# A change to a kernel

A Trainium2 kernel in raw Bass. Each change is traced through the code before it is run; then its result is given, and at the end why.

## The inputs

The reference program's inputs, by name, type and shape:

~~~text
x: float32 [16, 56, 128]
ctx_1024: float32 [16, 1500, 128]
L0_attn_Wqk_t: float32 [128, 128]
L0_attn_Wv_t: float32 [128, 128]
L0_attn_Wo_t: float32 [128, 128]
L0_attn_tau_t: float32 [16, 1, 1]
L0_attn_Wqk_c: float32 [128, 128]
L0_attn_Wv_c: float32 [128, 128]
L0_attn_Wo_c: float32 [128, 128]
L0_attn_tau_c: float32 [8, 1, 1]
L0_attn_ln1_w: float32 [128]
L0_attn_ln1_b: float32 [128]
L0_attn_ln2_w: float32 [128]
L0_attn_ln2_b: float32 [128]
L0_attn_gamma1: float32 [128]
L0_attn_gamma2: float32 [128]
L0_xattn_wq: float32 [128, 128]
L0_xattn_bq: float32 [128]
L0_xattn_wk: float32 [128, 128]
L0_xattn_bk: float32 [128]
L0_xattn_wv: float32 [128, 128]
L0_xattn_bv: float32 [128]
L0_xattn_wo: float32 [128, 128]
L0_xattn_bo: float32 [128]
L0_ffn_gate_w: float32 [8, 128]
L0_ffn_wg: float32 [8, 512, 128]
L0_ffn_wu: float32 [8, 512, 128]
L0_ffn_wd: float32 [8, 128, 512]
~~~

## The kernel

This version passes the check below. Parts that the changes do not touch are left out, as marked.

~~~python
from contextlib import ExitStack
import numpy as np
import concourse.bass as bass
from concourse import mybir
F32 = mybir.dt.float32
F32R = mybir.dt.float32r
ALU = mybir.AluOpType
ACT = mybir.ActivationFunctionType
AX = mybir.AxisListType
B, N, D, S = 16, 56, 128, 1500
H, DH = 16, 8
CH, CD = 8, 16
E, I = 8, 512
EPS = 1e-5
PAIRS = B // 2
PITCH = 64
HQ = H * N
HALF = HQ // 2
KT, KR = 12, S // 12
KC = 3
KW = S // KC
# ... lines 22 to 27 left out
MATS = ["Wqk_t", "Wv_t", "Wo_t", "Wqk_c", "Wv_c", "Wo_c", "wq", "wk", "wv", "wo0", "wo1", "wo2", "wo3"]
ROWS = ["gamma1", "gamma2", "bv", "bo"]
COLS = ["ln1_w", "ln1_b", "ln2_w", "ln2_b", "bq", "bk", "tau_t", "tau_c"]
class Steps:
    def __init__(self, engine, sem):
        self.engine, self.sem, self.base, self.n = engine, sem, 0, 0
    def mark(self, instruction):
        instruction.then_inc(self.sem, 1)
        self.n += 1
    def wait(self):
        self.engine.wait_ge(self.sem, self.base + self.n)
    def again(self, engine):
        self.engine = engine
# ... lines 41 to 47 left out
def shape_constants():
    row = np.arange(128)
    ident = np.eye(128)
    head = (row[:, None] // DH == np.arange(H)[None, :]) * 1.0
# ... lines 52 to 57 left out
    before = np.broadcast_to((np.arange(E)[None, :] < np.arange(E)[:, None]) * 1.0, (128, E, E)).reshape(128, -1)
# ... lines 59 to 65 left out
    return np.concatenate(lots, axis=1), at
def build(nc, x_in, ctx_in, mats_in, rows_in, cols_in, gate_in, consts_in, const_at, wgu_in, wd_in, out):
    ctx = ExitStack()
    with ctx:
        def sb(name, shape, dt=F32):
            return ctx.enter_context(nc.sbuf_tensor(name, shape, dt))
        def sem(name):
            return ctx.enter_context(nc.semaphore(name))
        PS = ctx.enter_context(nc.psum_tensor("PS", [128, 8, 512], F32))
        X = sb("X", [128, PAIRS, D])
# ... lines 76 to 80 left out
        MAT = {n: mats[:, k, :] for k, n in enumerate(MATS)}
        ROW = {n: rows[:, k, :] for k, n in enumerate(ROWS)}
        COL = {n: cols[:, k:k + 1] for k, n in enumerate(COLS)}
        C = {n: consts[:, a:a + w] for n, (a, w) in const_at.items()}
# ... lines 85 to 88 left out
        T = sb("T", [128, PAIRS * 128])
# ... lines 90 to 100 left out
        def layernorm(dve, step, number, src, dst):
# ... lines 102 to 104 left out
            step.wait()
# ... lines 106 to 127 left out
        def later(n, first):
            return not isinstance(n, int) or n >= first
# ... lines 130 to 139 left out
        k_ready = sem("k_ready")
# ... lines 141 to 157 left out
        def project_values(pe, b, j, u, c, bank=MISC):
            if c == 0:
                pe.wait_ge(ctx_loaded[j], 16 * (u + 1))
            for t in range(4):
                k0 = KR * (4 * c + t)
                last = nc.tensor.matmul(bank[0:KR, 128 * t:128 * t + 128], ctxT[:, j, k0:k0 + KR], MAT["wv"],
                                        start=True, stop=True)
            last.then_inc(v_projected, 1)
        def read_keys(act, b, j, u, c):
            if c == 0:
                if later(b, 2):
                    act.wait_ge(stack_loaded[j], 16 * STACK_DMAS * u)
                    act.wait_ge(max_scored, QT7 * KC * (b - 1))
            if later(b, 1):
                act.wait_ge(k_lo_ready, KC * (b - 1) + c + 1)
            act.wait_ge(k_projected, KC * b + c + 1)
            k = slice(KW * c, KW * c + KW)
            nc.scalar.activation(k_hi[:, j, k], MISC[:, 0:KW], ACT.Identity, bias=COL["bk"])
            nc.scalar.activation(k_full[:, k], MISC[:, 0:KW], ACT.Identity, bias=COL["bk"]
                                 ).then_inc(k_ready, 1)
        def lower_keys(pool, b, j, u):
            if later(b, 2):
                pool.wait_ge(stack_loaded[j], 16 * STACK_DMAS * u)
            for c in range(KC):
                pool.wait_ge(k_ready, KC * b + c + 1)
                k = slice(KW * c, KW * c + KW)
                nc.gpsimd.tensor_tensor(k_lo[:, j, k], k_full[:, k], k_hi[:, j, k].bitcast(F32), ALU.subtract
                                        ).then_inc(k_lo_ready, 1)
        def read_values(dve, b, j, c, bank=MISC):
            dve.wait_ge(v_projected, KC * b + c + 1)
            if c == 0 and later(b, 2):
                dve.wait_ge(pv_done, KT * (b - 1))
            nc.vector.tensor_tensor(
                values[:, j, 4 * c:4 * c + 4, :, 0:2 * DH],
                bank[0:KR, :].rearrange("p (t g d) -> p t g d", t=4, g=H // 2),
                ROW["bv"][0:KR].rearrange("p (g d) -> p g d", g=H // 2).unsqueeze(1)
                .broadcast_to([KR, 4, H // 2, 2 * DH]), ALU.add).then_inc(v_ready, 1)
        s1 = ExitStack()
        def sb1(name, shape, dt=F32):
            return s1.enter_context(nc.sbuf_tensor(name, shape, dt))
        with s1:
            Z = sb1("Z", [128, PAIRS, D])
            Y = sb1("Y", [128, PAIRS, D])
            qkT = sb1("qkT", [128, PAIRS * 128])
            v_all = sb1("v_all", [N, B, D])
            coef = sb1("coef", [128, 3])
            scaled = sb1("scaled", [128, PAIRS * 128])
            squared = sb1("squared", [128, PAIRS * 128])
            qk_pair = sb1("qk_pair", [128, 2, 128])
            v_pair = sb1("v_pair", [N, 2, 2, D])
            q_block = sb1("q_block", [128, 2, 2, HQ])
            q_square = sb1("q_square", [128, 2, 2, HQ])
            row_max = sb1("row_max", [128, 2, H])
            row_sum = sb1("row_sum", [128, 2, H])
            probs = sb1("probs", [128, 2, HQ])
            probsT = sb1("probsT", [N, 2, H, 128])
# ... lines 214 to 222 stand in the diff
            y_ready = sem("y_ready")
            y_turned = sem("y_turned")
            y_copied = sem("y_copied")
            coef_ready = sem("coef_ready")
# ... lines 227 to 243 left out
            turned = sem("turned")
            turned_copied = [sem("turned_copied_0"), sem("turned_copied_1")]
            pv1_done = sem("pv1_done")
            pv1_copied = sem("pv1_copied")
# ... lines 248 to 255 stand in the diff
            gram_shifted = sem("gram_shifted")
            gram_exp = sem("gram_exp")
            gram_ready = sem("gram_ready")
            mixed = sem("mixed")
# ... lines 260 to 262 left out
            TURN = PS[0:N, 4:6, :]
            HEADS = PS[:, 6, :]
            OUT1 = PS[:, 7, 0:D]
            def batch_block(src, p, e):
                v = src[:, :].rearrange("q (b n) -> q b n", n=PITCH)
# ... lines 268 to 273 stand in the diff
                def _(sp):
                    sp.dma_start(X[:, :, :], x_in).then_inc(x_loaded, 16)
                    sp.dma_start(consts[:, :], consts_in).then_inc(consts_loaded, 16)
                    sp.dma_start(cols[:, :], cols_in).then_inc(consts_loaded, 16)
# ... lines 278 to 283 left out
                def _(pool):
# ... lines 285 to 289 left out
                    def blocks(p, j):
                        if later(p, 2):
                            pool.wait_ge(logits_done, p - 1)
                        nc.gpsimd.tensor_tensor(by_head(q_block[:, j, 0, :]), batch_block(scaled, p, 0), HEAD_MASK, ALU.mult)
                        for e in range(2):
                            last = nc.gpsimd.tensor_tensor(by_head(q_square[:, j, e, :]), batch_block(squared, p, e),
                                                           HEAD_MASK, ALU.mult)
                        last.then_inc(blocks_pool, 1)
                    for p in range(3):
                        blocks(p, p % 2)
                    def turn(p, j, u):
# ... lines 301 to 306 stand in the diff
                    nc.gpsimd.memset(values[:, :, :, :, :], 1.0).then_inc(cleared, 1)
                    lower_keys(pool, 1, 1, 0)
                @block.scalar
                def _(act):
                    act.wait_ge(consts_loaded, 48)
                    for c in range(2):
                        act.wait_ge(y_turned, c + 1)
                        nc.scalar.activation(T[:, c * 512:(c + 1) * 512], PS[:, c, :], ACT.Identity,
                                             bias=COL["ln1_b"], scale=COL["ln1_w"]).then_inc(y_copied, 1)
                    for c in range(2):
                        act.wait_ge(qk_projected, c + 1)
                        nc.scalar.copy(qkT[:, c * 512:(c + 1) * 512], PS[:, 2 + c, :]).then_inc(qk_read, 1)
                    act.wait_ge(qk_read, 2)
                    def copy_qk(p, j):
                        if later(p, 2):
                            act.wait_ge(logits_done, p - 1)
                        nc.scalar.copy(qk_pair[:, j, :], qkT[:, bass.ts(p, 128)]).then_inc(qk_copied, 1)
                    def copy_v(p, j):
                        nc.scalar.copy(v_pair[:, j, :, :], v_all[:, bass.ts(p, 2), :]).then_inc(v_copied, 1)
                    def exp(p, j):
                        act.wait_ge(shifted_ready, p + 1)
                        nc.scalar.activation(probs[:, j, :], probs[:, j, :], ACT.Exp).then_inc(exp_ready, 1)
                    copy_qk(0, 0)
                    copy_qk(1, 1)
                    for c in range(4):
                        act.wait_ge(v1_projected, c + 1)
                        nc.scalar.copy(v_all[:, 4 * c:4 * c + 4, :],
                                       PS[0:N, 4 + c, :].rearrange("p (b d) -> p b d", b=4)).then_inc(v_all_ready, 1)
# ... lines 335 to 338 left out
                    def turn(p, j, u):
                        if exists(p + 2, PAIRS):
                            copy_qk(p + 2, j)
                        for a in range(2):
                            act.wait_ge(turned, 2 * p + a + 1)
                            nc.scalar.copy(probsT[:, j, 8 * a:8 * a + 8, :], TURN.rearrange("p a (h n) -> p (a h) n", h=4)
# ... lines 345 to 348 left out
                        nc.scalar.copy(heads_out[:, j, :, :], HEADS.rearrange("p (e n) -> p e n", e=2)
                                       ).then_inc(pv1_copied, 1)
                        if exists(p + 2, PAIRS):
                            copy_v(p + 2, j)
                    pipelined(act, turn, PAIRS)
                    for c in range(KC):
# ... lines 355 to 375 stand in the diff
                                       PS[:, 2 * c:2 * c + 2, :].rearrange("p a (b d) -> p (a b) d", b=4)
                                       ).then_inc(mixed_copied, 1)
                @block.vector
                def _(dve):
# ... lines 380 to 382 left out
                    step.mark(layernorm(dve, step, 0, X, Z))
                    step.wait()
                    layernorm(dve, step, 1, Z, Y).then_inc(y_ready, 1)
# ... lines 386 to 392 stand in the diff
                    nc.vector.tensor_scalar(scaled[:, :], qkT[:, :], coef[:, 0:1], None, ALU.mult)
                    nc.vector.scalar_tensor_tensor(squared[:, :], qkT[:, :], coef[:, 1:2], qkT[:, :], ALU.mult, ALU.mult
                                                   ).then_inc(scaled_ready, 1)
                    def blocks(p, j):
                        if later(p, 2):
                            dve.wait_ge(logits_done, p - 1)
                        nc.vector.tensor_tensor(by_head(q_block[:, j, 1, :]), batch_block(scaled, p, 1), HEAD_MASK, ALU.mult
# ... lines 400 to 402 left out
                    def shift(p, j):
                        dve.wait_ge(logits_done, p + 1)
                        for a in range(2):
                            last = nc.vector.tensor_reduce(out=row_max[:, j, 8 * a:8 * a + 8], in_=logit_half(j, a),
                                                           axis=AX.X, op=ALU.max)
                        last.then_inc(max_done, 1)
                        dve.wait_ge(max_done, p + 1)
                        if later(p, 2):
                            dve.wait_ge(turned, 2 * (p - 1))
                        for a in range(2):
                            last = nc.vector.tensor_tensor(
                                by_head(probs[:, j, a * HALF:(a + 1) * HALF]), logit_half(j, a),
                                row_max[:, j, 8 * a:8 * a + 8].unsqueeze(2).broadcast_to([128, 8, N]), ALU.subtract)
                        last.then_inc(shifted_ready, 1)
                    def normalise(p, j):
                        dve.wait_ge(exp_ready, p + 1)
                        tile = by_head(probs[:, j, :])
                        nc.vector.tensor_reduce(out=row_sum[:, j, :], in_=tile, axis=AX.X, op=ALU.add).then_inc(sum_done, 1)
# ... lines 421 to 423 left out
                        nc.vector.tensor_tensor(tile, tile, row_sum[:, j, :].unsqueeze(2).broadcast_to([128, H, N]),
                                                ALU.mult).then_inc(probs_ready, 1)
                    nc.vector.tensor_copy(sel[:, 0, :], C["sel_hi"]).then_inc(out1_added, 1)
                    nc.vector.tensor_copy(sel[:, 1, :], C["sel_lo"])
                    nc.vector.tensor_copy(sel[:, 2, :], C["neg_ident"]).then_inc(sel_ready, 1)
                    dve.wait_ge(scaled_ready, 1)
                    for p in range(3):
                        blocks(p, p % 2)
                        if p == 0:
                            dve.wait_ge(weights_loaded, 32)
                            nc.vector.tensor_tensor(wo_scaled[:, 0, :], MAT["Wo_t"], ROW["gamma1"], ALU.mult)
                            step.mark(nc.vector.tensor_tensor(wo_scaled[:, 1, :], MAT["Wo_c"], ROW["gamma2"], ALU.mult))
                            step.wait()
                            for k in range(4):
                                last = nc.vector.tensor_scalar(wo_quarter[:, k, :], wo_scaled[:, 0, :],
                                                               C["quarter"][:, k:k + 1], None, ALU.mult)
# ... lines 440 to 442 left out
                    def add_heads(p):
                        dve.wait_ge(out1_done, p + 1)
                        nc.vector.tensor_tensor(Z[:, bass.ds(p, 1), :], Z[:, bass.ds(p, 1), :], OUT1.unsqueeze(1), ALU.add
                                                ).then_inc(out1_added, 1)
                    def turn(p, j, u):
# ... lines 448 to 451 left out
                        if later(p, 1):
                            add_heads(p - 1)
                        if exists(p + 1, PAIRS):
                            normalise(p + 1, 1 - j)
                    pipelined(dve, turn, PAIRS)
                    add_heads(PAIRS - 1)
# ... lines 458 to 469 stand in the diff
                        dve.wait_ge(gram_done, c + 1)
                        step.mark(nc.vector.scalar_tensor_tensor(
                            part, PS[:, 2 * c:2 * c + 2, :].rearrange("p a (b d) -> p (a b) d", b=4), coef[:, 2:3], mask,
                            ALU.mult, ALU.add))
                        step.wait()
                        step.mark(nc.vector.tensor_reduce(out=gmax[:, 8 * c:8 * c + 8], in_=part, axis=AX.X, op=ALU.max))
                        step.wait()
                        nc.vector.tensor_tensor(part, part, gmax[:, 8 * c:8 * c + 8].unsqueeze(2).broadcast_to([128, 8, D]),
                                                ALU.subtract).then_inc(gram_shifted, 1)
                    for c in range(2):
                        part, total = gram[:, 8 * c:8 * c + 8, :], gsum[:, 8 * c:8 * c + 8]
                        dve.wait_ge(gram_exp, c + 1)
                        step.mark(nc.vector.tensor_reduce(out=total, in_=part, axis=AX.X, op=ALU.add))
                        step.wait()
                        step.mark(nc.vector.reciprocal(total, total))
                        step.wait()
                        nc.vector.tensor_tensor(part, part, total.unsqueeze(2).broadcast_to([128, 8, D]), ALU.mult
# ... lines 487 to 490 left out
                    for c in range(2):
                        dve.wait_ge(outc_done, c + 1)
                        nc.vector.tensor_tensor(X[:, 4 * c:4 * c + 4, :], X[:, 4 * c:4 * c + 4, :],
# ... lines 494 to 498 left out
                def _(pe):
                    def turn_tokens():
                        for c in range(2):
                            for p in range(4):
                                last = nc.tensor.transpose(PS[:, c, 128 * p:128 * p + 128], Y[:, 4 * c + p, :], C["ident"])
# ... lines 504 to 508 left out
                    for c in range(2):
                        pe.wait_ge(y_copied, c + 1)
                        nc.tensor.matmul(PS[:, 2 + c, :], MAT["Wqk_t"], T[:, c * 512:(c + 1) * 512], start=True, stop=True
                                         ).then_inc(qk_projected, 1)
                    for b in range(B):
                        mm = nc.tensor.matmul(PS[0:N, 4 + b // 4, 128 * (b % 4):128 * (b % 4) + 128], Tb[:, b, 0:N],
                                              MAT["Wv_t"], start=True, stop=True)
                        if b % 4 == 3:
                            mm.then_inc(v1_projected, 1)
                    def logits(p, j, a, turned_half=False):
                        if a == 0:
# ... lines 520 to 522 left out
                            if later(p, 2):
                                pe.wait_ge(shifted_ready, p - 1)
                        for e in range(2):
                            nc.tensor.matmul(PS[PITCH * e:PITCH * e + PITCH, 2 * j + a, 0:HALF],
# ... lines 527 to 536 left out
                    def turn_probs(p, j, a):
                        for h in range(8):
                            last = nc.tensor.transpose(PS[0:N, 4 + h // 4, 128 * (h % 4):128 * (h % 4) + 128],
                                                       probs[:, j, (8 * a + h) * N:(8 * a + h + 1) * N], C["ident"])
                        last.then_inc(turned, 1)
                    def attend(p, j):
# ... lines 543 to 545 left out
                        for e in range(2):
                            for k in range(4):
                                last = nc.tensor.matmul(
                                    PS[32 * k:32 * k + 32, 6, 256 * e:256 * e + 256], v_pair[:, j, e, 32 * k:32 * k + 32],
                                    probsT[:, j, 4 * k:4 * k + 4, PITCH * e:PITCH * e + PITCH], start=True, stop=True)
                        last.then_inc(pv1_done, 1)
                    def project_heads(p, j):
# ... lines 553 to 556 left out
                        for k in range(4):
                            for e in range(2):
                                last = nc.tensor.matmul(PS[PITCH * e:PITCH * e + PITCH, 7, 0:D],
                                                        heads_out[:, j, e, PITCH * k:PITCH * k + PITCH], wo_quarter[:, k, :],
# ... lines 561 to 568 left out
                    def turn(p, j, u):
                        if later(p, 1):
# ... lines 571 to 582 left out
                    def first_keys(b):
                        for c in range(KC):
                            if b == 0 and c == 0:
                                pe.wait_ge(out1_added, PAIRS + 1)
                            else:
                                pe.wait_ge(k_ready, KC * b + c)
                            project_keys(pe, b, b, 0, c)
                    first_keys(0)
# ... lines 591 to 612 stand in the diff
                        project_values(pe, 0, 0, 0, c, (SPARE, MISC)[c])
                    for c in range(2):
                        pe.wait_ge(gram_ready, c + 1)
                        for g in range(8 * c, 8 * c + 8):
                            last = nc.tensor.matmul(PS[:, g // 4, 128 * (g % 4):128 * (g % 4) + 128], gram[:, g, :],
                                                    wo_scaled[:, 1, :], start=True, stop=True)
                        last.then_inc(mixed, 1)
                    pe.wait_ge(mixed_copied, 2)
                    pe.wait_ge(vc_ready, 2)
                    for c in range(2):
                        for p in range(4 * c, 4 * c + 4):
# ... lines 624 to 630 stand in the diff
        s2 = ExitStack()
        def sb2(name, shape, dt=F32):
            return s2.enter_context(nc.sbuf_tensor(name, shape, dt))
        with s2:
            MAX_SLOTS = [3, 2, 2, 2, 2, 2, 2, 2, 2, 2, 0, 0]
# ... lines 636 to 641 stand in the diff
            STACK_DMAS = 3 * GROUPS
            q_all = sb2("q_all", [128, B * PITCH])
            Y2 = q_all[:, :].rearrange("p (a d) -> p a d", a=PAIRS)
            q_hi = sb2("q_hi", [128, B * PITCH], F32R)
            q_lo = sb2("q_lo", [128, B * PITCH], F32R)
            k_stack = sb2("k_stack", [SHIFT_ROW + 1, 2, GROUPS, S], F32R)
            q_block_hi = sb2("q_block_hi", [128, 2, HQ], F32R)
            q_block_lo = sb2("q_block_lo", [128, 2, HQ], F32R)
            q_stack = sb2("q_stack", [128, 2, HQ], F32R)
            chunk_max = sb2("chunk_max", [128, QT7, KC])
            P = sb2("P", [KR, 3, HQ])
            ones_row = P[:, :, :].rearrange("p a n -> p (a n)")[0:1, 0:S]
            heads_sum = sb2("heads_sum", [128, 4 * N])
            heads_out2 = sb2("heads_out2", [128, 4 * N])
# ... lines 656 to 662 left out
            q_blocks = sem("q_blocks")
            q_selected = sem("q_selected")
            q_stacked = sem("q_stacked")
            max_taken = sem("max_taken")
# ... lines 667 to 675 left out
            OSUM = PS[:, 6, 0:4 * N]
            with nc.Block() as block:
                @block.sync
                def _(sp):
                    def load_stack(b, j):
                        if isinstance(b, int) and b < 2:
                            sp.wait_ge(k_lo_ready, KC * (b + 1))
# ... lines 683 to 694 left out
                    def period(b, j, u):
                        if exists(b + 2, B):
                            sp.wait_ge(cleared, 1)
                            sp.wait_ge(v_projected, KC * (b + 1))
                            load_ctx(sp, b + 2, j)
                        if exists(b + 1, B):
                            load_stack(b + 1, 1 - j)
                    pipelined(sp, period, B)
                @block.gpsimd
                def _(pool):
                    nc.gpsimd.memset(ones_row, 1.0).then_inc(ones_ready, 1)
                    layernorm_power(pool, 3)
# ... lines 707 to 716 stand in the diff
                    def period(b, j, u):
                        if exists(b + 2, B):
                            pool.wait_ge(q_selected, 2 * (b + 1))
                            blocks(b + 2, j)
                            lower_keys(pool, b + 2, j, u + 1)
                    pipelined(pool, period, B)
                @block.scalar
                def _(act):
                    for c in range(2):
                        act.wait_ge(y2_turned, c + 1)
                        nc.scalar.copy(T[:, c * 512:(c + 1) * 512], PS[:, c, :]).then_inc(y2_copied, 1)
                    def stack_queries(b, j, a):
                        if a == 0 and later(b, 2):
                            act.wait_ge(s_done, KT * (b - 1))
                        act.wait_ge(q_selected, 2 * b + a + 1)
                        nc.scalar.copy(q_stack[:, j, a * HALF:(a + 1) * HALF], MISC[:, 0:HALF]).then_inc(q_stacked, 1)
                    def exps(b, t):
                        act.wait_ge(s_done, KT * b + t + 1)
                        if later(b, 1) or t >= 3:
                            act.wait_ge(pv_done, KT * b + t - 2)
                        nc.scalar.activation(P[:, t % 3, :].rearrange("p (a n) -> p a n", a=2),
                                             PS[0:KR, 2 * (t % 2):2 * (t % 2) + 2, 0:HALF], ACT.Exp).then_inc(p_ready, 1)
                    def copy_sums(b):
                        act.wait_ge(pv_done, KT * (b + 1))
                        act.wait_ge(o_scaled, b + 1)
                        nc.scalar.copy(heads_sum[:, :], OSUM).then_inc(o_copied, 1)
                    for a in range(2):
                        stack_queries(0, 0, a)
                    def period(b, j, u):
                        for t in range(KT):
                            exps(b, t)
                            if exists(b + 2, B) and t in KEY_SLOTS:
                                read_keys(act, b + 2, j, u + 1, KEY_SLOTS.index(t))
                            if exists(b + 1, B) and t in STACK_SLOTS:
                                stack_queries(b + 1, 1 - j, STACK_SLOTS.index(t))
                            if t == 0 and later(b, 1):
                                copy_sums(b - 1)
                    pipelined(act, period, B)
                    copy_sums(B - 1)
                @block.vector
                def _(dve):
                    step = steps_of["dve"].again(dve)
                    layernorm(dve, step, 3, X, Y2).then_inc(y2_ready, 1)
                    dve.wait_ge(y2_ready, 1)
                    nc.vector.tensor_tensor(X[:, :, :], X[:, :, :], ROW["bo"].unsqueeze(1).broadcast_to([128, PAIRS, D]),
                                            ALU.add).then_inc(o_scaled, 1)
                    dve.wait_ge(q_projected, 2)
                    step.mark(nc.vector.tensor_scalar(q_all[:, :].rearrange("p (a n) -> p a n", a=2), PS[:, 2:4, :],
                                                      COL["bq"], DH ** -0.5, ALU.add, ALU.mult))
                    step.wait()
                    step.mark(nc.vector.tensor_copy(q_hi[:, :], q_all[:, :]))
                    step.wait()
                    nc.vector.tensor_tensor(q_lo[:, :], q_all[:, :], q_hi[:, :].bitcast(F32), ALU.subtract
                                            ).then_inc(q_split, 1)
# ... lines 771 to 777 stand in the diff
                        dve.wait_ge(max_taken, QT7 * KC * b + tiles.stop * KC)
                        if later(b, 1):
                            dve.wait_ge(q_selected, 2 * b)
                        nc.vector.tensor_reduce(out=max_col[:, tiles, SHIFT_ROW], in_=chunk_max[:, tiles, :], axis=AX.X,
                                                op=ALU.max).then_inc(max_ready, 1)
                    def take_chunks(b, j, chunks):
                        for n in chunks:
                            take_max(b, j, n)
                            for a in range(2):
                                if n == HALF_TILES[a].stop * KC - 1:
                                    join_max(b, a)
                    def invert(b, a):
                        half = slice(2 * N * a, 2 * N * a + 2 * N)
                        dve.wait_ge(den_done, b + 1)
                        nc.vector.reciprocal(heads_out2[:, half], MISC[:, half]).then_inc(den_inverted, 1)
                    def scale_heads(b):
                        dve.wait_ge(den_inverted, 2 * b + 2)
                        nc.vector.tensor_tensor(heads_out2[:, :], heads_out2[:, :], heads_sum[:, :], ALU.mult
                                                ).then_inc(o_scaled, 1)
                    def residual(b, j, u):
                        dve.wait_ge(out_done, b + 1)
                        r = slice(PITCH * j, PITCH * j + N)
                        nc.vector.tensor_tensor(X[r, bass.ds(u, 1), :], X[r, bass.ds(u, 1), :],
                                                MISC[r, 0:D].unsqueeze(1), ALU.add).then_inc(x2_ready, 1)
                    take_chunks(0, 0, range(QT7 * KC))
                    def period(b, j, u):
                        for t in range(KT):
                            first, rest = max_chunks(t)
                            if exists(b + 1, B):
# ... lines 807 to 809 left out
                            if later(b, 1):
# ... lines 811 to 816 left out
                            if exists(b + 1, B):
                                take_chunks(b + 1, 1 - j, rest)
                    pipelined(dve, period, B)
                    for a in range(2):
                        invert(B - 1, a)
                    scale_heads(B - 1)
                    residual(B - 1, 1, PAIRS - 1)
                @block.tensor
                def _(pe):
                    pe.wait_ge(y2_ready, 1)
                    for c in range(2):
                        for p in range(4):
                            last = nc.tensor.transpose(PS[:, c, 128 * p:128 * p + 128], Y2[:, 4 * c + p, :], C["ident"])
                        last.then_inc(y2_turned, 1)
                    for c in range(2):
                        pe.wait_ge(y2_copied, c + 1)
                        nc.tensor.matmul(PS[:, 2 + c, :], MAT["wq"], T[:, c * 512:(c + 1) * 512], start=True, stop=True
                                         ).then_inc(q_projected, 1)
                    released = [None]
                    def shared_bank(after):
                        if released[0]:
                            pe.wait_ge(*released[0])
# ... lines 839 to 852 stand in the diff
                        nc.tensor.matmul(MISC[:, 0:HALF], sel[:, 0, :], q_block_hi[:, j, cols_], start=True, stop=False)
                        c0, c1 = a * HALF, (a + 1) * HALF
                        for t in range(QT7):
# ... lines 856 to 861 left out
                    def scores(b, j, u, t):
# ... lines 863 to 865 left out
                        if later(b, 1) or t >= 2:
                            pe.wait_ge(p_ready, KT * b + t - 1)
                        if t == KT - 1 and exists(b + 2, B):
                            pe.wait_ge(k_lo_ready, KC * (b + 3))
                        for g in range(GROUPS):
                            o = g % 2 * GH * N
                            last = nc.tensor.matmul(PS[0:KR, 2 * (t % 2) + g // 2, o:o + GH * N],
                                                    k_stack[:, j, g, KR * t:KR * t + KR],
                                                    q_stack[0:SHIFT_ROW + 1, j, g * GH * N:(g + 1) * GH * N],
                                                    start=True, stop=True)
                        last.then_inc(s_done, 1)
                    def weigh(b, j, t):
                        pe.wait_ge(p_ready, KT * b + t + 1)
                        if t == 0:
                            if later(b, 1):
                                pe.wait_ge(o_copied, b)
                            pe.wait_ge(v_ready, KC * (b + 1))
                        for r in range(2):
                            for k in range(4):
                                g = 4 * r + k
                                last = nc.tensor.matmul(PS[32 * k:32 * k + 32, 6, 2 * N * r:2 * N * r + 2 * N],
                                                        values[:, j, t, g, :], P[:, t % 3, 2 * N * g:2 * N * g + 2 * N],
# ... lines 888 to 890 left out
                    def denominators(b):
                        pe.wait_ge(o_copied, b + 1)
                        shared_bank((den_inverted, 2 * b + 2))
                        nc.tensor.matmul(MISC[:, 0:4 * N], C["den"], heads_sum[:, :], start=True, stop=True
                                         ).then_inc(den_done, 1)
                    def project_out(b, j):
                        pe.wait_ge(o_scaled, b + 2)
                        shared_bank((x2_ready, b + 1))
                        for n in range(4):
                            last = nc.tensor.matmul(MISC[PITCH * j:PITCH * j + N, 0:D], heads_out2[:, N * n:N * n + N],
                                                    MAT[f"wo{n}"], start=(n == 0), stop=(n == 3))
                        last.then_inc(out_done, 1)
                    for n in range(QT7 * KC):
# ... lines 904 to 945 left out
        with s3:
# ... lines 947 to 991 left out
            with nc.Block() as block:
                @block.sync
                def _(sp):
# ... lines 995 to 1015 left out
                    sp.dma_start(out, X[:, :, :]).then_inc(stored, 16)
# ... lines 1017 to 1032 left out
                def _(act):
                    for c in range(2):
                        act.wait_ge(y3_turned, c + 1)
                        nc.scalar.copy(T_hi[:, 8 * c:8 * c + 8, :], PS[:, c, :].rearrange("p (b n) -> p b n", n=PITCH))
                        nc.scalar.copy(T[:, c * 512:(c + 1) * 512], PS[:, c, :]).then_inc(y3_copied, 1)
                    def round_weights(e, j, u):
# ... lines 1039 to 1041 left out
                        nc.scalar.copy(w_hi[:, j, :], w_gate_up[:, j, :]).then_inc(w_rounded, 1)
                    round_weights(0, 0, 0)
                    act.wait_ge(route_shifted, 1)
                    nc.scalar.activation(weight[:, :, :], weight[:, :, :], ACT.Exp).then_inc(route_exp, 1)
# ... lines 1046 to 1056 left out
                def _(dve):
                    step = steps_of["dve"].again(dve)
                    dve.wait_ge(x2_ready, B)
                    layernorm(dve, step, 4, X, Y3).then_inc(y3_ready, 1)
# ... lines 1061 to 1064 left out
                    step.wait()
# ... lines 1066 to 1070 left out
                    step.wait()
# ... lines 1072 to 1075 left out
                    step.wait()
                    step.mark(nc.vector.tensor_tensor(beats[:, :, :, :], beats[:, :, :, :], ties[:, :, :, :], ALU.add))
                    step.wait()
                    step.mark(nc.vector.tensor_reduce(out=rank[:, :, :], in_=beats[:, :, :, :], axis=AX.X, op=ALU.add))
                    step.wait()
# ... lines 1081 to 1083 left out
                    step.wait()
                    step.mark(nc.vector.tensor_reduce(out=weight_sum[:, :], in_=weight[:, :, :], axis=AX.X, op=ALU.add))
                    step.wait()
                    step.mark(nc.vector.reciprocal(weight_sum[:, :], weight_sum[:, :]))
                    step.wait()
                    step.mark(nc.vector.tensor_tensor(weight[:, :, :], weight[:, :, :],
                                                      weight_sum[:, :].unsqueeze(2).broadcast_to([128, PAIRS, E]), ALU.mult))
                    step.wait()
# ... lines 1092 to 1207 left out
~~~

## The check

Each version is built for the chip and then run in the instruction-level simulator with its race detector on. The run must end, and the outputs must be finite and agree with the reference within bounds. A version can fail by a data race, a semaphore race, a deadlock, NaN or inf, wrong values, a read of memory that it has not written, or a refusal by the build. The simulator fills memory that was never written with NaN and refuses most reads of bytes that still belong to an earlier tile.

## Change 1, to the kernel above

~~~diff
--- before.py
+++ after.py
@@ -214,9 +214,8 @@
             heads_out = sb1("heads_out", [128, 2, 2, 4 * PITCH])
             wo_quarter = sb1("wo_quarter", [128, 4, D])
             wo_scaled = sb1("wo_scaled", [128, 2, D])
-            qk2 = sb1("qk2", [128, PAIRS, D])
-            qk_c = sb1("qk_c", [128, PAIRS, D])
-            negsq_c = sb1("negsq_c", [128, PAIRS, D])
+            gram_left = sb1("gram_left", [128, B, D])
+            gram_right = sb1("gram_right", [128, B, D])
             gram = sb1("gram", [128, B, D])
             gmax = sb1("gmax", [128, B])
             gsum = sb1("gsum", [128, B])
@@ -248,8 +247,9 @@
             out1_done = sem("out1_done")
             out1_added = sem("out1_added")
             qkc_projected = sem("qkc_projected")
-            qkc_ready = sem("qkc_ready")
-            squares_c = sem("squares_c")
+            right_ready = sem("right_ready")
+            left_ready = sem("left_ready")
+            left_filled = sem("left_filled")
             vc_projected = sem("vc_projected")
             vc_ready = sem("vc_ready")
             gram_done = sem("gram_done")
@@ -268,6 +268,8 @@
                 return v[:, bass.ds(2 * p + e, 1), 0:N].broadcast_to([128, H, N])
             def by_head(tile):
                 return tile.rearrange("p (h n) -> p h n", n=N)
+            T2 = q_block[:, :, :, :].rearrange("p a e n -> p (a e n)")[:, 0:2 * B * PITCH].rearrange(
+                "p (b a n) -> p b a n", b=B, a=2)
             HEAD_MASK = C["head"].unsqueeze(2).broadcast_to([128, H, N])
             with nc.Block() as block:
                 @block.sync
@@ -301,6 +303,7 @@
                         if exists(p + 3, PAIRS):
                             blocks(p + 3, 1 - j)
                     pipelined(pool, turn, PAIRS)
+                    nc.gpsimd.memset(gram_left[:, :, :], -0.5).then_inc(left_filled, 1)
                     layernorm_power(pool, 2)
                     nc.gpsimd.memset(max_col[:, :, :].bitcast(F32), 0.0)
                     lower_keys(pool, 0, 0, 0)
@@ -355,21 +358,26 @@
                         read_keys(act, 0, 0, 0, c)
                     for c in range(2):
                         act.wait_ge(y_turned, c + 3)
-                        nc.scalar.activation(T[:, c * 512:(c + 1) * 512], PS[:, c, :], ACT.Identity,
-                                             bias=COL["ln2_b"], scale=COL["ln2_w"]).then_inc(y_copied, 1)
-                    for c in range(2):
+                        once = PS[:, c, :].rearrange("p (b n) -> p b n", n=PITCH).unsqueeze(2)
+                        nc.scalar.activation(T2[:, 8 * c:8 * c + 8, :, :], once.broadcast_to([128, B // 2, 2, PITCH]),
+                                             ACT.Identity, bias=COL["ln2_b"], scale=COL["ln2_w"]).then_inc(y_copied, 1)
+                    for c in range(4):
                         act.wait_ge(qkc_projected, c + 1)
-                        nc.scalar.copy(qk_c[:, 4 * c:4 * c + 4, :],
-                                       PS[:, 2 + c, :].rearrange("p (b d) -> p b d", b=4)).then_inc(qkc_ready, 1)
+                        r = slice(0, PITCH)
+                        nc.scalar.copy(gram_right[r, 4 * c:4 * c + 4, :], PS[r, 2 + c, :].rearrange("p (b d) -> p b d", b=4))
+                        r = slice(PITCH, 2 * PITCH)
+                        nc.scalar.activation(gram_right[r, 4 * c:4 * c + 4, :],
+                                             PS[r, 2 + c, :].rearrange("p (b d) -> p b d", b=4), ACT.Square
+                                             ).then_inc(right_ready, 1)
                     for c in range(2):
                         act.wait_ge(vc_projected, c + 1)
-                        nc.scalar.copy(qkT[:, c * 512:(c + 1) * 512], PS[:, 4 + c, :]).then_inc(vc_ready, 1)
+                        nc.scalar.copy(qkT[:, c * 512:(c + 1) * 512], PS[:, 6 + c, :]).then_inc(vc_ready, 1)
                     for c in range(KC):
                         read_keys(act, 1, 1, 0, c)
-                    for c in range(2):
-                        act.wait_ge(gram_shifted, c + 1)
-                        nc.scalar.activation(gram[:, 8 * c:8 * c + 8, :], gram[:, 8 * c:8 * c + 8, :], ACT.Exp
-                                             ).then_inc(gram_exp, 1)
+                        if c < 2:
+                            act.wait_ge(gram_shifted, c + 1)
+                            nc.scalar.activation(gram[:, 8 * c:8 * c + 8, :], gram[:, 8 * c:8 * c + 8, :], ACT.Exp
+                                                 ).then_inc(gram_exp, 1)
                     for c in range(2):
                         act.wait_ge(mixed, c + 1)
                         nc.scalar.copy(gram[:, 8 * c:8 * c + 8, :],
@@ -386,7 +394,7 @@
                     dve.wait_ge(consts_loaded, 48)
                     nc.vector.tensor_scalar(coef[:, 0:1], COL["tau_t"], 2.0 / DH ** 0.5, None, ALU.mult)
                     nc.vector.tensor_scalar(coef[:, 1:2], COL["tau_t"], -1.0 / DH ** 0.5, None, ALU.mult)
-                    nc.vector.tensor_scalar(coef[:, 2:3], COL["tau_c"], 1.0 / N ** 0.5, None, ALU.mult
+                    nc.vector.tensor_scalar(coef[:, 2:3], COL["tau_c"], 2.0 / N ** 0.5, None, ALU.mult
                                             ).then_inc(coef_ready, 1)
                     dve.wait_ge(coef_ready, 1)
                     dve.wait_ge(qk_read, 2)
@@ -458,12 +466,13 @@
                     dve.wait_ge(out1_added, PAIRS + 1)
                     layernorm(dve, step, 2, Z, Y).then_inc(y_ready, 1)
                     step.mark(nc.vector.tensor_tensor(X[:, :, :], X[:, :, :], Z[:, :, :], ALU.add))
-                    for c in range(2):
-                        dve.wait_ge(qkc_ready, c + 1)
-                        tiles = slice(4 * c, 4 * c + 4)
-                        nc.vector.tensor_scalar(qk2[:, tiles, :], qk_c[:, tiles, :], 2.0, None, ALU.mult)
-                        nc.vector.scalar_tensor_tensor(negsq_c[:, tiles, :], qk_c[:, tiles, :], -1.0, qk_c[:, tiles, :],
-                                                       ALU.mult, ALU.mult).then_inc(squares_c, 1)
+                    dve.wait_ge(left_filled, 1)
+                    step.mark(nc.vector.memset(gram_left[PITCH // 2:PITCH, :, :], 0.0))
+                    step.wait()
+                    for c in range(4):
+                        dve.wait_ge(qkc_projected, c + 1)
+                        nc.vector.tensor_copy(gram_left[0:N, 4 * c:4 * c + 4, :],
+                                              PS[0:N, 2 + c, :].rearrange("p (b d) -> p b d", b=4)).then_inc(left_ready, 1)
                     mask = C["block"].unsqueeze(1).broadcast_to([128, 8, D])
                     for c in range(2):
                         part = gram[:, 8 * c:8 * c + 8, :]
@@ -591,22 +600,26 @@
                     pe.wait_ge(y_ready, 2)
                     turn_tokens()
                     pe.wait_ge(y_copied, 4)
-                    for p in range(PAIRS):
-                        mm = nc.tensor.matmul(PS[:, 2 + p // 4, 128 * (p % 4):128 * (p % 4) + 128],
-                                              T[:, 128 * p:128 * p + 128], MAT["Wqk_c"], start=True, stop=True)
-                        if p % 4 == 3:
+                    for b in range(B):
+                        twice = T2[:, b, :, :].rearrange("p a n -> p (a n)")
+                        mm = nc.tensor.matmul(PS[:, 2 + b // 4, 128 * (b % 4):128 * (b % 4) + 128], twice, MAT["Wqk_c"],
+                                              start=True, stop=True)
+                        if b % 4 == 3:
                             mm.then_inc(qkc_projected, 1)
-                    for c in range(2):
-                        nc.tensor.matmul(PS[:, 4 + c, :], MAT["Wv_c"], T[:, c * 512:(c + 1) * 512], start=True, stop=True
+                    pe.wait_ge(k_ready, KC)
+                    for c in range(2):
+                        nc.tensor.matmul(PS[:, 6 + c, :], MAT["Wv_c"], T2[:, 8 * c:8 * c + 8, 0, :], start=True, stop=True
                                          ).then_inc(vc_projected, 1)
-                    pe.wait_ge(squares_c, 2)
-                    for e in range(2):
-                        for p in range(PAIRS):
-                            r = slice(PITCH * e, PITCH * e + N)
-                            o = PS[:, 2 * e + p // 4, 128 * (p % 4):128 * (p % 4) + 128]
-                            nc.tensor.matmul(o, qk2[r, p, :], qk_c[r, p, :], start=True, stop=False)
-                            last = nc.tensor.matmul(o, C["ones"][r, :], negsq_c[r, p, :], start=False, stop=True)
-                        last.then_inc(gram_done, 1)
+                    for b in range(B):
+                        if b % 4 == 0:
+                            pe.wait_ge(right_ready, b // 4 + 1)
+                            pe.wait_ge(left_ready, b // 4 + 1)
+                        r = slice(0, PITCH + N)
+                        mm = nc.tensor.matmul(PS[:, b // 4, 128 * (b % 4):128 * (b % 4) + 128], gram_left[r, b, :],
+                                              gram_right[r, b, :], start=True, stop=True)
+                        if b % 8 == 7:
+                            mm.then_inc(gram_done, 1)
+                    pe.wait_ge(vc_ready, 2)
                     first_keys(1)
                     pe.wait_ge(k_ready, 2 * KC)
                     for c in range(2):
@@ -624,7 +637,8 @@
                             for e in range(2):
                                 last = nc.tensor.matmul(
                                     PS[PITCH * e:PITCH * e + PITCH, 4 + c, 128 * (p % 4):128 * (p % 4) + 128],
-                                    qkT[:, 128 * p + PITCH * e:128 * p + PITCH * e + PITCH], gram[:, 8 * e + p, :], start=True, stop=True)
+                                    qkT[:, 128 * p + PITCH * e:128 * p + PITCH * e + PITCH], gram[:, 2 * p + e, :],
+                                    start=True, stop=True)
                         last.then_inc(outc_done, 1)
                     pe.wait_ge(v_ready, 1)
                     project_values(pe, 0, 0, 0, 2, SPARE)
@@ -636,6 +650,8 @@
             KEY_SLOTS, VALUE_SLOTS, STACK_SLOTS, DEN_SLOT, OUT_SLOT = [0, 2, 4], [1, 3, 5], [8, 10], 6, 9
             HALF_TILES = [slice(0, -(-HALF // 128)), slice(-(-HALF // 128), QT7)]
             assert sum(MAX_SLOTS) == QT7 * KC
+            def max_bank(b, j, n):
+                return 4 + (j + n) % 2 if later(b, 1) else n % 6
             def max_chunks(t):
                 n = list(range(sum(MAX_SLOTS[:t]), sum(MAX_SLOTS[:t + 1])))
                 return n[:1], n[1:]
@@ -707,10 +723,10 @@
                     def blocks(b, j):
                         for part, dst in ((q_hi, q_block_hi), (q_lo, q_block_lo)):
                             q = part[:, :].bitcast(F32).rearrange("p (b n) -> p b n", n=PITCH)[:, bass.ds(b, 1), 0:N]
-                            last = nc.gpsimd.tensor_tensor(dst[:, j, :].rearrange("p (h n) -> p h n", h=H),
-                                                           q.broadcast_to([128, H, N]),
-                                                           C["head"].unsqueeze(2).broadcast_to([128, H, N]), ALU.mult)
-                        last.then_inc(q_blocks, 1)
+                            nc.gpsimd.tensor_tensor(dst[:, j, :].rearrange("p (h n) -> p h n", h=H),
+                                                    q.broadcast_to([128, H, N]),
+                                                    C["head"].unsqueeze(2).broadcast_to([128, H, N]), ALU.mult
+                                                    ).then_inc(q_blocks, 1)
                     pool.wait_ge(q_split, 1)
                     blocks(0, 0)
                     blocks(1, 1)
@@ -771,7 +787,7 @@
                     def take_max(b, j, n):
                         dve.wait_ge(max_scored, QT7 * KC * b + n + 1)
                         nc.vector.tensor_reduce(out=chunk_max[:, n // KC, n % KC:n % KC + 1],
-                                                in_=PS[:, 4 + (j + n) % 2, 0:KW], axis=AX.X, op=ALU.max
+                                                in_=PS[:, max_bank(b, j, n), 0:KW], axis=AX.X, op=ALU.max
                                                 ).then_inc(max_taken, 1)
                     def join_max(b, a):
                         tiles = HALF_TILES[a]
@@ -839,14 +855,17 @@
                         released[0] = after
                     def max_scores(b, j, n):
                         if n == 0:
-                            pe.wait_ge(q_blocks, b + 1)
+                            pe.wait_ge(q_blocks, 2 * b + 1)
                             pe.wait_ge(k_ready, KC * (b + 1))
-                        if later(b, 1) or n >= 2:
+                        if later(b, 1):
                             pe.wait_ge(max_taken, QT7 * KC * b + n - 1)
+                        elif n >= 6:
+                            pe.wait_ge(max_taken, n - 5)
                         t, c = n // KC, n % KC
-                        nc.tensor.matmul(PS[:, 4 + (j + n) % 2, 0:KW], q_block_hi[:, j, 128 * t:128 * t + 128],
+                        nc.tensor.matmul(PS[:, max_bank(b, j, n), 0:KW], q_block_hi[:, j, 128 * t:128 * t + 128],
                                          k_hi[:, j, KW * c:KW * c + KW], start=True, stop=True).then_inc(max_scored, 1)
                     def select_queries(b, j, a):
+                        pe.wait_ge(q_blocks, 2 * b + 2)
                         pe.wait_ge(max_ready, 2 * b + a + 1)
                         shared_bank((q_stacked, 2 * b + a + 1))
                         cols_ = slice(a * HALF, (a + 1) * HALF)
~~~

### Trace

**Step 1. The hunks in order.**
1. SBUF: `qk2`, `qk_c`, `negsq_c` ([128, 8, 128] each) give way to `gram_left`, `gram_right` ([128, 16, 128] each).
2. Semaphores `qkc_ready`, `squares_c` give way to `right_ready`, `left_ready`, `left_filled`.
3. `T2`: a view [128, 16, 2, 64] of the first 2048 of `q_block`'s 3584 columns.
4. Pool: memset of `gram_left` to -0.5, incrementing `left_filled`.
5. ScalarE: writes `T2` twice by broadcast; reads banks 2+c (c = 0..3) into `gram_right`; reads banks 6+c into `qkT`; the gram Exp moves into the `read_keys` loop.
6. `coef[:, 2:3]` factor 1 becomes 2.
7. VectorE: memset `gram_left[32:64]` to 0, then copies from banks 2+c into `gram_left[0:56]`.
8. TensorE: 16 projections into banks 2..5, `Wv_c` into banks 6, 7, one gram matmul per batch into banks 0..3, new waits on `k_ready`, `vc_ready`.
9. `gram` index `8*e+p` becomes `2*p+e`.
10. `max_bank`: banks `n % 6` for b = 0.
11. Pool: `q_blocks` incremented twice per batch.
12. `take_max` reads `max_bank`.
13. `max_scores` and `select_queries` waits on `q_blocks` and `max_taken`.

**Step 2. Space.** Out: 3 × 4096 = 12288 bytes per partition. In: 2 × 8192 = 16384. Growth is 4 KiB; the total cannot be formed, since lines 76 to 80, 85 to 88 and 90 to 100 are left out.

**Step 3. `T2` over `q_block`.** Is `q_block` still in use when ScalarE writes it? Its users are the Pool and VectorE `blocks` and, by the `logits_done` waits, the logits matmuls. The write waits `y_turned >= c + 3`. That follows `pe.wait_ge(y_ready, 2)`, which follows `dve.wait_ge(out1_added, PAIRS + 1)`, after the last pair's heads, whose chain passes through the last logits. Shapes: `once` is [128, 8, 1, 64], broadcast to [128, 8, 2, 64], matching `T2[:, 8c:8c+8]`. Both halves are written before `pe.wait_ge(y_copied, 4)` passes. Ordered.

**Step 4. Filling `gram_left`.** The Pool memset covers all bytes; VectorE's memset waits `left_filled >= 1`; `step.wait()` separates that memset from the copies that overlap it on rows 32..55. Start partition 32 with 32 partitions is one whole quadrant. Result: rows 0..55 hold q, rows 56..63 hold 0, rows 64..127 hold -0.5. All three writes are chained by semaphores.

**Step 5. Banks 2..5, the two readers.** TensorE increments `qkc_projected` at b = 3, 7, 11, 15, giving 1..4 for banks 2, 3, 4, 5. For c = 0:
- ScalarE: `act.wait_ge(qkc_projected, c + 1)`, then `nc.scalar.copy(gram_right[r, ...], PS[r, 2 + c, :]...)` with `r = slice(0, PITCH)`: bank 2, partitions 0..63.
- VectorE: `dve.wait_ge(qkc_projected, c + 1)`, then `tensor_copy(gram_left[0:N, ...], PS[0:N, 2 + c, :]...)`: bank 2, partitions 0..55.

Both reads touch quadrants 0 and 1 of bank 2. Does any line order them? ScalarE's earlier waits in this stretch are on `y_turned` and those in `read_keys` (`k_projected`); it has none on `left_ready`. VectorE's are `out1_added`, `left_filled`, its own step semaphore and those in `layernorm`; it has none on `right_ready`. `right_ready` and `left_ready` are waited on by TensorE alone. The same value 1 of one semaphore releases both engines. c = 2 (value 3, bank 4) and c = 3 (value 4, bank 5) repeat the pattern.

The removed block had VectorE wait `qkc_ready` and read `qk_c` in SBUF, so ScalarE was the only reader of the projection in PSUM; that wait went out with it.

The Trainium skill, "PSUM — Partial Sum Buffer", states that two different engines on one bank and quadrant at once raise `PSUM_COLLISION`, a ScalarE read against a VectorE read included, and that different quadrants of a bank are safe. The Square on partitions 64..127 (quadrants 2, 3) is therefore clear of VectorE's read, but the copy on 0..63 is not. Finding: an unordered PSUM bank conflict on banks 2, 3, 4 and 5.

**Step 6. TensorE writes around those reads.** While bank 2 is read, TensorE writes bank 3 onward: different banks. `Wv_c` writes banks 6, 7 after `k_ready >= 3`, which covers `read_keys` for b = 0; bank 7's `OUT1` reads ended with `out1_added`. The definitions of `MISC` and `SPARE` are left out. `first_keys(1)` now follows `vc_ready >= 2`, so ScalarE has emptied banks 6 and 7 by then.

Gram matmuls write bank `b // 4`. Bank 0 (b = 0) needs `right_ready`, `left_ready >= 1`; banks 0, 1 were last read by the `T2` activations, covered by `y_copied >= 4`. Bank 2 (b = 8) waits both at 3, and its readers were c = 0. Bank 3 (b = 12) waits both at 4. `right_ready` sits on the Square only; the copy precedes it on ScalarE's queue, which the same PSUM page calls strict FIFO, without stating a completion order for two instructions. That point is secondary to step 5.

**Step 7. Gram arithmetic.** `twice` is [128, 128], so output rows 0..63 and 64..127 both hold batch b's projection. With rows 0..119 contracted: rows 0..55 give Σ q_i q_j, rows 56..63 meet zeros, rows 64..119 give -0.5 Σ q_j². Times 2/√N this is (2qq − q²)/√N, the old expression. The index: old bank `2e + p // 4` held gram `8e + p`; the new layout holds batch b at gram b, and batch = 2p + e. Hunk 9 matches. `gram_done` fires at b = 7, 15: values 1, 2, for banks 0–1 and 2–3, as VectorE reads them.

**Step 8. Deadlock from the moved Exp.** ScalarE: `read_keys(1, c=0)`, Exp 0, `read_keys(c=1)`, Exp 1, `read_keys(c=2)`. Exp 0 needs `gram_shifted >= 1`, which needs `gram_done >= 1`, issued before `first_keys(1)`. TensorE's `k_ready >= 4, 5, 6` waits come after both `gram_done` increments, and VectorE's shifts need nothing later from ScalarE. `read_keys(1, c)` waits `k_lo_ready >= c + 1` from Pool's `lower_keys(0)`, which the new memset only delays. No cycle.

**Step 9. `q_blocks`.** Batch b gives 2b+1 (hi) and 2b+2 (lo). b = 0: `max_scores` waits 1, `select_queries` 2; b = 7: 15, 16; b = 15: 31, 32. `max_scores` reads only `q_block_hi`. Counts agree; one engine increments.

**Step 10. `max_bank` for b = 0.** HQ = 896 gives seven tiles and 21 chunks, equal to `sum(MAX_SLOTS)` = 3 + 9 × 2. n = 0..5 use banks 0..5; n = 6 reuses bank 0 after `max_taken >= 1`; n = 20 uses bank 2 after 15, covering n = 14. Earlier readers of banks 0..3 (`y2_copied`, `q_all`) precede `q_split`, hence `q_blocks >= 1`. For b = 1, n = 0 waits 21 − 1 = 20: reads to n = 19 are done, and n = 20 is on bank 2, not bank 5. The waits at the head of `scores` (lines 863 to 865) are left out; `q_stack` for b = 0 needs `max_ready >= 2`, after `max_taken >= 21`.

**Step 11. Weighing.** Arithmetic, counts and liveness close in steps 3, 4 and 7 to 10. Step 5 does not close: ScalarE and VectorE read quadrants 0 and 1 of banks 2..5 with no order between them on any schedule, four times. It comes before the gram matmuls and before the second block. The space total is unknown but grows little. The forecast is a failure by data race, a PSUM bank conflict first met on bank 2.

Verdict before the run: it fails with a data race (chance of passing: 10 in 100).

### Result

The version failed with a data race.

~~~text
PsumBankConflict: PSUM bank conflict (core 0): Activation READ(PS) and the earlier DVE READ(PS) both use PSUM bank 2, partitions 0-31, and nothing orders them: the earlier instruction is DVE instruction #161 and engine Activation is only synchronized with DVE instructions through #158.
Prior Instruction I-617 : DVE TensorCopy wait:S[qkc_projected]>=1 out=[dt.float32@gram_left_set:[[2048, 56], [1, 512]]] in=[dt.float32@PS_set+1024:[[4096, 56], [1, 512]]]  update:S[left_ready]++1
Current Instruction I-321 : ACT TensorCopy wait:S[qkc_projected]>=1 out=[dt.float32@gram_right_set:[[2048, 64], [1, 512]]] in=[dt.float32@PS_set+1024:[[4096, 64], [1, 512]]] 
~~~

## Trying a fix

Step 5 found this fault. The message's I-321 (Activation) and I-617 (DVE) are its two readers of bank 2, both released by `qkc_projected` >= 1. This repair must order them for all four `c`; waiting on `right_ready` restores the removed ScalarE-first order.

~~~diff
--- before.py
+++ after.py
@@ -471,5 +471,5 @@
                     step.wait()
                     for c in range(4):
-                        dve.wait_ge(qkc_projected, c + 1)
+                        dve.wait_ge(right_ready, c + 1)
                         nc.vector.tensor_copy(gram_left[0:N, 4 * c:4 * c + 4, :],
                                               PS[0:N, 2 + c, :].rearrange("p (b d) -> p b d", b=4)).then_inc(left_ready, 1)
~~~

VectorE now reads bank `2 + c` after the Square of that `c`, hence after the copy queued before it and, through ScalarE, after the projection. ScalarE needs nothing from these VectorE copies to reach `right_ready` 4, so no cycle appears; TensorE still waits for both counts. Space is unchanged from a version that built. The remaining risk is a later fault hidden by this one, in the second block's new banks or in left-out lines. Chance of passing: 86 in 100.

The patched version passed the check.

The run confirms that ordering the two copies is enough for the check (the patched version was not run on a chip). The patch cures the fault. `right_ready` is incremented by the Square, so VectorE also waits for that read of quadrants 2 and 3, and their permitted overlap is given up. An increment of its own on ScalarE's copy, with VectorE waiting on it, or `act.wait_ge(left_ready, c + 1)` before that copy would be another place. The second must replace the patch, because with VectorE waiting on `right_ready` the two engines would wait for each other. Neither was tested.

## Why change 1 failed

The deciding rule comes from the Trainium skill, "PSUM — Partial Sum Buffer": two engines on one bank and 32-partition quadrant at once collide, read against read included. In the kernel before the change ScalarE alone read the `Wqk_c` projection out of PSUM.

A run on the chip would be spoiled when the reads overlap: that page reports `PSUM_COLLISION`, status 1004 and mostly wrong data for colliding readers.

The trace in hindsight. Step 5 decided it and holds; the trace named no second fault, and the run of the patched version showed none.

Among the steps resting on left-out lines: step 2 (space total), step 3 (the logits matmuls as readers of `q_block`), step 5 (VectorE's layernorm waits), step 6 (`MISC`, `SPARE`), step 10 (`QT7`, the head of `scores`).

Settled: the build accepted the extra 4096 bytes. The patched version keeps the gram arithmetic, the moved Exp, the `q_blocks` counts and `max_bank`, and it passed the check with them, which bears out the conclusions of steps 7 to 10 in the simulator. Step 6's doubt over ScalarE's copy without an increment now bears on VectorE's wait as well, because that wait learns of the copy only through the later Square; the check accepted it. The failing run stopped at bank 2, so the conflicts on banks 3 to 5 were not shown one by one; the patched line covers all four values of `c`.

To carry over. When a change gives a second engine access to PSUM, list the bank and 32-partition quadrant of each access, read or write. Two accesses by different engines that share a bank and quadrant must be ordered, even when both only read.
